# Radial-factor pipeline of the `prepare` phase: edge-length loads prefetched three groups ahead into four buffers, and the hidden-layer matmul issued one group early

A Trainium2 kernel in raw Bass, reviewed for correctness before it was run.

## The reference

~~~python
import numpy as np
import jax
import jax.numpy as jnp
def _softmax(x, axis=-1):
    return jax.nn.softmax(x, axis=axis)
def _gelu(x):
    return jax.nn.gelu(x, approximate=True)
def _silu(x):
    return jax.nn.silu(x)
def _sigmoid(x):
    return jax.nn.sigmoid(x)
def _layernorm(x, axis=-1, eps=1e-05):
    m = jnp.mean(x, axis=axis, keepdims=True)
    v = jnp.var(x, axis=axis, keepdims=True)
    return (x - m) / jnp.sqrt(v + eps)
def _scatter_add(tgt, idx, src, axis=0):
    return tgt.at[idx].add(src)
def _segment_sum(src, seg, n):
    return jax.ops.segment_sum(src, seg, n)
kernel_name = 'mk_gnn_preln_d2_gnn_r32_39b532'
def setup_inputs(seed: int=0):
    np.random.seed(seed)
    _w = jnp.asarray
    def _rec_inputs():
        import jax
        import jax.numpy as jnp
        _gk = jax.random.key(seed)
        x = -0.0003713 + 1 * jax.random.normal(jax.random.fold_in(_gk, 1), (50000, 256), jnp.float32)
        src = jax.random.randint(jax.random.fold_in(_gk, 2), (25000,), 0, 50000, jnp.int32)
        dst = jnp.minimum((50000 * jax.random.uniform(jax.random.fold_in(_gk, 3), (25000,)) ** 2.0).astype(jnp.int32), 49999)
        _o = jnp.argsort(dst, stable=True)
        src = src[_o]
        dst = dst[_o]
        edge_attr_10 = jax.random.uniform(jax.random.fold_in(_gk, 12), (25000, 10), jnp.float32, 0.0, 1)
        edge_attr_4 = 0.00109026 + 0.999989 * jax.random.normal(jax.random.fold_in(_gk, 13), (25000, 4), jnp.float32)
        return (x, src, dst, edge_attr_10, edge_attr_4)
    x, src, dst, edge_attr_10, edge_attr_4 = _rec_inputs()
    def _L0_gnn_setup():
        import jax, jax.numpy as jnp
        import numpy as np
        MUL = 64
        N_NODES = 50000
        N_EDGES = 25000
        NUM_NEIGHBORS = 16.0
        SILU_NORM = 1.679177
        key = jax.random.key(seed)
        ks = jax.random.split(key, 9)
        node_in = jax.random.normal(ks[0], (N_NODES, 4 * MUL), dtype=jnp.float32)
        edge_src = jax.random.randint(ks[1], (N_EDGES,), 0, N_NODES)
        edge_dst = jax.random.randint(ks[2], (N_EDGES,), 0, N_NODES)
        edge_attr = jax.random.normal(ks[3], (N_EDGES, 4), dtype=jnp.float32)
        edge_len_emb = jax.random.uniform(ks[4], (N_EDGES, 10), dtype=jnp.float32)
        w_00_0 = jax.random.normal(ks[5], (MUL, MUL), dtype=jnp.float32)
        w_11_0 = jax.random.normal(ks[6], (MUL, MUL), dtype=jnp.float32)
        w_01_1 = jax.random.normal(ks[7], (MUL, MUL), dtype=jnp.float32)
        w_10_1 = jax.random.normal(ks[8], (MUL, MUL), dtype=jnp.float32)
        kf = jax.random.split(jax.random.fold_in(key, 1), 2)
        fc_w1 = jax.random.normal(kf[0], (10, 64), dtype=jnp.float32)
        fc_w2 = jax.random.normal(kf[1], (64, 1), dtype=jnp.float32)
        return {'node_in': node_in, 'edge_attr': edge_attr, 'edge_len_emb': edge_len_emb, 'w_00_0': w_00_0, 'w_11_0': w_11_0, 'w_01_1': w_01_1, 'w_10_1': w_10_1, 'fc_w1': fc_w1, 'fc_w2': fc_w2, 'edge_src': edge_src, 'edge_dst': edge_dst}
    _L0_gnn_all = _L0_gnn_setup()
    _L0_gnn_in = {k: v for k, v in _L0_gnn_all.items() if k in ('w_00_0', 'w_11_0', 'w_01_1', 'w_10_1', 'fc_w1', 'fc_w2')}
    del _L0_gnn_all
    def _L1_gnn_setup():
        import jax, jax.numpy as jnp
        import numpy as np
        ALPHA = 0.2
        N_NODES, N_EDGES, N_FEAT, N_HID, N_HEADS = (50000, 25000, 256, 32, 8)
        key = jax.random.key(seed)
        k_h, k_w, k_a, k_s, k_d = jax.random.split(key, 5)
        h = jax.random.normal(k_h, (N_NODES, N_FEAT), dtype=jnp.float32)
        W = jax.random.normal(k_w, (N_HEADS, N_FEAT, N_HID), dtype=jnp.float32) * 0.05
        a = jax.random.normal(k_a, (N_HEADS, 2 * N_HID), dtype=jnp.float32) * 0.05
        src = jax.random.randint(k_s, (N_EDGES,), 0, N_NODES, dtype=jnp.int32)
        dst = jax.random.randint(k_d, (N_EDGES,), 0, N_NODES, dtype=jnp.int32)
        return {'h': h, 'W': W, 'a': a, 'src': src, 'dst': dst}
    _L1_gnn_all = _L1_gnn_setup()
    _L1_gnn_in = {k: v for k, v in _L1_gnn_all.items() if k in ('W', 'a')}
    del _L1_gnn_all
    return {'x': x, 'src': src, 'dst': dst, 'edge_attr_10': edge_attr_10, 'edge_attr_4': edge_attr_4, 'L0_gnn_w_00_0': _L0_gnn_in['w_00_0'], 'L0_gnn_w_11_0': _L0_gnn_in['w_11_0'], 'L0_gnn_w_01_1': _L0_gnn_in['w_01_1'], 'L0_gnn_w_10_1': _L0_gnn_in['w_10_1'], 'L0_gnn_fc_w1': _L0_gnn_in['fc_w1'], 'L0_gnn_fc_w2': _L0_gnn_in['fc_w2'], 'L1_gnn_W': _L1_gnn_in['W'], 'L1_gnn_a': _L1_gnn_in['a']}
def reference(x, src, dst, edge_attr_10, edge_attr_4, L0_gnn_w_00_0, L0_gnn_w_11_0, L0_gnn_w_01_1, L0_gnn_w_10_1, L0_gnn_fc_w1, L0_gnn_fc_w2, L1_gnn_W, L1_gnn_a):
    import jax
    import jax.numpy as jnp
    def _L0_gnn_ref(node_in, edge_attr, edge_len_emb, w_00_0, w_11_0, w_01_1, w_10_1, fc_w1, fc_w2, edge_src, edge_dst):
        import jax, jax.numpy as jnp
        import numpy as np
        MUL = 64
        N_NODES = 50000
        N_EDGES = 25000
        NUM_NEIGHBORS = 16.0
        SILU_NORM = 1.679177
        src = node_in[edge_src]
        s0 = src[:, :MUL]
        s1 = src[:, MUL:].reshape(-1, MUL, 3)
        a0 = edge_attr[:, 0:1]
        a1 = edge_attr[:, 1:4]
        alpha = np.float32(1.0 / np.sqrt(2.0 * MUL))
        inv_sqrt3 = np.float32(1.0 / np.sqrt(3.0))
        out0 = alpha * (jnp.einsum('ei,io->eo', s0 * a0, w_00_0) + inv_sqrt3 * jnp.einsum('eim,em,io->eo', s1, a1, w_11_0))
        out1 = alpha * (jnp.einsum('ei,io,em->eom', s0, w_01_1, a1) + jnp.einsum('eim,io->eom', s1 * a0[:, :, None], w_10_1))
        msg_ang = jnp.concatenate([out0, out1.reshape(-1, 3 * MUL)], axis=1)
        h = jax.nn.silu(edge_len_emb @ fc_w1 / np.float32(np.sqrt(10.0))) * np.float32(SILU_NORM)
        msg_rad = h @ fc_w2 / np.float32(np.sqrt(64.0))
        messages = msg_ang * msg_rad
        agg = jax.ops.segment_sum(messages, edge_dst, num_segments=node_in.shape[0])
        return agg / np.float32(np.sqrt(NUM_NEIGHBORS))
    def _L1_gnn_ref(h, W, a, src, dst):
        import jax, jax.numpy as jnp
        import numpy as np
        ALPHA = 0.2
        N_NODES, N_EDGES, N_FEAT, N_HID, N_HEADS = (50000, 25000, 256, 32, 8)
        N = h.shape[0]
        H, _, D = W.shape
        Wh = jnp.einsum('nf,hfd->hnd', h, W)
        a1, a2 = (a[:, :D], a[:, D:])
        s1 = jnp.einsum('hnd,hd->hn', Wh, a1)
        s2 = jnp.einsum('hnd,hd->hn', Wh, a2)
        e = jax.nn.leaky_relu(s1[:, src] + s2[:, dst], ALPHA)
        seg_max = jax.vmap(lambda x: jax.ops.segment_max(x, dst, num_segments=N))(e)
        ex = jnp.exp(e - seg_max[:, dst])
        denom = jax.vmap(lambda x: jax.ops.segment_sum(x, dst, num_segments=N))(ex)
        attn = ex / denom[:, dst]
        msg = attn[:, :, None] * Wh[:, src]
        out = jax.vmap(lambda m: jax.ops.segment_sum(m, dst, num_segments=N))(msg)
        return jnp.transpose(out, (1, 0, 2)).reshape(N, H * D)
    h = jnp.maximum(_layernorm(x, axis=-1), 0.0)
    x = x + _L0_gnn_ref(h, edge_attr_4, edge_attr_10, L0_gnn_w_00_0, L0_gnn_w_11_0, L0_gnn_w_01_1, L0_gnn_w_10_1, L0_gnn_fc_w1, L0_gnn_fc_w2, src, dst)
    h = jnp.maximum(_layernorm(x, axis=-1), 0.0)
    x = x + _L1_gnn_ref(h, L1_gnn_W, L1_gnn_a, src, dst)
    return x
_drawn_inputs = setup_inputs
def setup_inputs(seed=0):
    import zlib
    import numpy as np
    out = dict(_drawn_inputs(seed))
    spreads = {}
    factors = {'L1_gnn_a': 8.0}
    for name, (base, spread) in spreads.items():
        noise = np.random.default_rng([zlib.crc32(name.encode()), seed]).standard_normal(out[name].shape)
        drawn = base * np.exp(spread * noise) if base else spread * noise
        out[name] = jnp.asarray(drawn.astype(out[name].dtype))
    for name, factor in factors.items():
        out[name] = (out[name] * factor).astype(out[name].dtype)
    return out
~~~

## The kernel before

This version passed the check below.

Parts that the change does not touch are left out, as marked.

~~~python
from contextlib import ExitStack
import numpy as np
import concourse.bass as bass
from concourse import mybir
P = 128
NODES, EDGES, FEAT = 50000, 25000, 256
MUL = 64
HEADS, HID = 8, 32
HIDDEN = 64
TILES = -(-EDGES // P)
EPAD = TILES * P
G = 4
NG = TILES // G
HALF = TILES // 2
GE = G * P
FW = FEAT + HEADS
PAD_NODE = NODES
DUMMY = NODES + 1
DUMMY_TILES = 2 * G
OUT_ROWS = DUMMY + DUMMY_TILES * P
SKIP = NODES + 10000
BIG = 1.0e30
EPS = 1e-5
SLOPE = 0.2
LEN_IN = 10
STEPS = 8
RECORD = 2 + 4 + LEN_IN
COPY_ROWS = 1024
COPY_LAST = NODES - (NG - 1) * COPY_ROWS
COPY_RUN = 16
assert TILES % G == 0 and TILES % 2 == 0 and COPY_LAST % COPY_RUN == 0 and 0 < COPY_LAST <= COPY_ROWS
W_SCALE = float(1.0 / np.sqrt(2.0 * MUL) * 1.679177 / np.sqrt(64.0) / np.sqrt(16.0))
W_SCALE_11 = float(W_SCALE / np.sqrt(3.0))
RADIAL_SCALE = float(1.0 / np.sqrt(10.0))
ALU = mybir.AluOpType
ACT = mybir.ActivationFunctionType
AX_X = mybir.AxisListType.X
F32 = mybir.dt.float32
I32 = mybir.dt.int32
SRC, LAST_ROW, FIRST_ROW, DST, END, START, FROM_PREV, FROM_NEXT = range(8)
# ... lines 41 to 43 left out
def wait_apart(eng, ticks, sem, value):
    if not isinstance(value, int) or value > 0:
        eng.wait_ge(sem, value)
        eng.sem_inc(ticks)
def for_groups(eng, depth, body):
    end = (NG - 2) // depth * depth
    for g in range(depth):
# ... lines 51 to 54 left out
    for g in range(end, NG):
        body(g, g % depth, g // depth)
def after(slot, n, depth, by=1):
    return (slot + by) % depth, n + (slot + by) // depth
def there(g):
    return not isinstance(g, int) or g < NG
def over_heads(ap, g=G):
    return ap.unsqueeze(3).broadcast_to([P, g, HEADS, HID])
def tiles_of(g):
    return bass.ds(g * G, G)
def edges_of(g):
    return bass.ds(g * GE, GE)
class Shared:
    pass
def order_edges(nc, io):
    PARTS = 4
    PART = EPAD // PARTS
    with ExitStack() as ctx:
        sb = lambda name, shape, dt=F32: ctx.enter_context(nc.sbuf_tensor(f"order_{name}", shape, dt))
        sem = lambda name: ctx.enter_context(nc.semaphore(f"order_{name}"))
# ... lines 75 to 111 left out
        def _(sp):
            for k in range(2):
                sp.dma_start(seen[:, k], io.dst[k:k + EPAD].rearrange("(h q p) -> q h p", h=2, p=P)).then_inc(seen_in, 16)
            with sp.If(is_unsorted(sp)):
# ... lines 116 to 120 left out
                with sp.Fori(0, TILES) as t:
                    edges = bass.ds(t * P, P)
                    later = bass.ds(t * P + 1, P)
                    sp.dma_start(record[:, 0:1], io.src[edges].unsqueeze(1)).then_inc(record_in, 16)
                    sp.dma_start(record[:, 1:2], io.dst[later].unsqueeze(1)).then_inc(record_in, 16)
                    sp.dma_start(record[:, 2:6].bitcast(F32), io.attr_rows[edges]).then_inc(record_in, 16)
                    sp.dma_start(record[:, 6:RECORD].bitcast(F32), io.lens_rows[edges]).then_inc(record_in, 16)
# ... lines 128 to 132 left out
                sp.dma_start(io.attr_w, whole[:, 2:6].rearrange("(t p) c -> p t c", p=P)).then_inc(working, 16)
                for c in range(LEN_IN):
                    sp.dma_start(io.lens_w[c], whole[:, 6 + c]).then_inc(working, 16)
                for at in (0, EPAD + 1):
                    sp.dma_start(io.dst_w[at:at + 1], io.dst[at:at + 1]).then_inc(working, 16)
                sp.wait_ge(working, 16 * (5 + LEN_IN))
            with sp.Else():
                sp.dma_start(io.src_w, io.src).then_inc(working, 16)
                sp.dma_start(io.dst_w, io.dst).then_inc(working, 16)
                sp.dma_start(io.attr_w, io.attr).then_inc(working, 16)
                sp.dma_start(io.lens_w, io.lens).then_inc(working, 16)
                sp.wait_ge(working, 64)
        @block.gpsimd
        def _(pool):
# ... lines 147 to 151 left out
            with pool.If(is_unsorted(pool)):
                with pool.Fori(0, TILES) as t:
                    wait_apart(pool, ticks, record_in, t * 64 + 64)
                    wait_apart(pool, ticks, ranked, t + 1)
                    pool.indirect_dma_start(io.table, bass.IndirectOffsetOnAxis(ap=rank[:], axis=0), record[:], None,
                                            bounds_check=EPAD - 1, oob_is_err=True).then_inc(sent, 16)
                pool.wait_ge(sent, 16 * TILES)
                pool.sem_inc(table_full)
# ... lines 160 to 162 left out
        def _(pe):
            pe.wait_ge(lower_made, 1)
            pe.wait_ge(checked, 1)
            pe.matmul(io.psum[0:1, 0, 0:1], fell[:], ones[:], start=True, stop=True).then_inc(counted, 1)
        @block.vector
        def _(dve):
# ... lines 169 to 179 left out
            with dve.If(is_unsorted(dve)):
                for c in range(PARTS):
                    dve.wait_ge(part_in, 16 * (c + 1))
                    dve.tensor_scalar(twice[:, c * PART:(c + 1) * PART], part_i[:], 2.0, None, ALU.mult).then_inc(part_used, 1)
                dve.wait_ge(own_in, 16)
                dve.tensor_scalar(own[:], own_i[:], 2.0, None, ALU.mult).then_inc(part_used, 1)
                dve.wait_ge(part_used, PARTS + 1)
                dve.wait_ge(lower_made, 3)
                with dve.Fori(0, TILES) as t:
                    mine = own[:, bass.ds(t, 1)]
                    tile = twice[:, bass.ds(t * P, P)]
                    for c in range(PARTS):
                        dve.tensor_scalar(compared[:], twice[:, c * PART:(c + 1) * PART], mine, 0.0, ALU.is_lt, ALU.add,
                                          accum_out=counts[:, c:c + 1]).then_inc(dve_step, 1)
                        wait_apart(dve, ticks, dve_step, t * STEPS + 3 + c)
                    dve.scalar_tensor_tensor(compared[:, 0:P], tile, mine, lower[:], ALU.is_equal, ALU.mult).then_inc(dve_step, 1)
                    wait_apart(dve, ticks, dve_step, t * STEPS + 3 + PARTS)
                    dve.tensor_reduce(counts[:, PARTS:PARTS + 1], compared[:, 0:P], AX_X, ALU.add).then_inc(dve_step, 1)
                    wait_apart(dve, ticks, dve_step, t * STEPS + 4 + PARTS)
                    dve.tensor_reduce(rank_f[:], counts[:], AX_X, ALU.add).then_inc(dve_step, 1)
                    wait_apart(dve, ticks, dve_step, t * STEPS + 5 + PARTS)
                    dve.tensor_scalar(tile, tile, -1.0, None, ALU.add).then_inc(dve_step, 1)
                    wait_apart(dve, ticks, dve_step, t * STEPS + 6 + PARTS)
                    dve.tensor_copy(rank[:], rank_f[:]).then_inc(ranked, 1)
                    wait_apart(dve, ticks, sent, t * 16 + 16)
            with dve.Else():
                dve.sem_inc(ticks)
def prepare(nc, io, sh):
    with ExitStack() as ctx:
        sb = lambda name, shape, dt=F32: ctx.enter_context(nc.sbuf_tensor(f"prepare_{name}", shape, dt))
        sem = lambda name: ctx.enter_context(nc.semaphore(f"prepare_{name}"))
        raw_place = sb("raw_place", [HALF, 2, P], I32)
        raw = sb("raw", [HALF, 4, 2, P], I32)
        own = sb("own", [HALF, 2, P])
        prv = sb("prv", [HALF, 2, P])
        nxt = sb("nxt", [HALF, 2, P])
        is_first = sb("is_first", [HALF, 2, P])
        is_last = sb("is_last", [HALF, 2, P])
        first_mask = sb("first_mask", [HALF, 2, P])
        last_mask = sb("last_mask", [HALF, 2, P])
        place = sb("place", [HALF, 2, P])
        dummy_i = sb("dummy_i", [HALF, 2, P], I32)
        dummy = sb("dummy", [HALF, 2, P])
        work = sb("work", [HALF, 2, P])
        ends = sb("ends", [HALF, 2, P])
        starts = sb("starts", [HALF, 2, P])
        cols = sb("cols", [HALF, 8, 2, P])
        one = sb("one", [HALF, 2, 1])
        a_all = sb("a_all", [P, HEADS, 2 * HID])
        wprod = sb("wprod", [P, HEADS, HID])
        attr = sb("attr", [P, TILES, 4])
        fc1 = sb("fc1", [LEN_IN, HIDDEN])
        fc2 = sb("fc2", [HIDDEN, 1])
        lens = sb("lens", [LEN_IN, 2, GE])
        hidden = sb("hidden", [HIDDEN, 2, GE])
        zeros = sb("zeros", [P, FEAT])
        edges_in = sem("edges_in")
        weights_in = sem("weights_in")
        lens_in = [sem(f"lens_in{s}") for s in range(2)]
        copied = sem("copied")
        masks_out = sem("masks_out")
        made = sem("made")
        dve_step = sem("dve_step")
        masks_made = sem("masks_made")
        cols_made = sem("cols_made")
        cols_turned = sem("cols_turned")
        hidden_in = sem("hidden_in")
        hidden_done = sem("hidden_done")
        factor_in = sem("factor_in")
        factor_used = sem("factor_used")
        block = ctx.enter_context(nc.Block())
        ps = sh.psum
        @block.sync
        def _(sp):
            for k, shift in enumerate((None, 0, 1, 2)):
                flat = io.src_w if shift is None else io.dst_w[shift:shift + EPAD]
                sp.dma_start(raw[:, k], flat.rearrange("(h q p) -> q h p", h=2, p=P)).then_inc(edges_in, 16)
            sp.dma_start(dummy_i[:], io.spare_rows).then_inc(edges_in, 16)
            sp.dma_start(fc1[:], io.fc_w1).then_inc(weights_in, 16)
            sp.dma_start(fc2[:], io.fc_w2).then_inc(weights_in, 16)
            sp.dma_start(sh.w_a[:], io.w_a.rearrange("(c p) n -> p c n", p=P)).then_inc(weights_in, 16)
            sp.dma_start(sh.w_b[:], io.w_b).then_inc(weights_in, 16)
            sp.dma_start(sh.w_c[:, :, 0:FEAT], io.w_c.rearrange("(c p) n -> p c n", p=P)).then_inc(weights_in, 16)
            sp.dma_start(a_all[:], io.a.partition_broadcast(P)).then_inc(weights_in, 16)
            sp.dma_start(attr[:], io.attr_w).then_inc(weights_in, 16)
            def group(g, slot, n):
                wait_past(sp, hidden_in, g - 1)
                sp.dma_start(lens[:, slot], io.lens_w[:, edges_of(g)]).then_inc(lens_in[slot], 16)
                rows = bass.ds(g * COPY_ROWS, COPY_LAST if isinstance(g, int) and g == NG - 1 else COPY_ROWS)
                sp.dma_start(io.nodes[rows].rearrange("(a b) c -> a (b c)", b=COPY_RUN),
                             io.x[rows].rearrange("(a b) c -> a (b c)", b=COPY_RUN)).then_inc(copied, 16)
            for_groups(sp, 2, group)
            sp.wait_ge(masks_made, 2)
            sp.dma_start(io.first_mask.rearrange("(h q p) -> q h p", h=2, p=P), first_mask[:]).then_inc(masks_out, 16)
            sp.dma_start(io.last_mask.rearrange("(h q p) -> q h p", h=2, p=P), last_mask[:]).then_inc(masks_out, 16)
            sp.wait_ge(made, 3)
            sp.dma_start(io.nodes[PAD_NODE:DUMMY], zeros[0:1]).then_inc(copied, 16)
            sp.dma_start(io.nodes[DUMMY:OUT_ROWS].rearrange("(a p) c -> p a c", p=P),
                         zeros[:].unsqueeze(1).broadcast_to([P, DUMMY_TILES, FEAT])).then_inc(copied, 16)
            sp.wait_ge(copied, 16 * (NG + 2))
            sp.wait_ge(masks_out, 32)
        @block.gpsimd
        def _(pool):
            pool.iota(sh.iota_i[:], [[1, P]], base=0, channel_multiplier=0).then_inc(made, 1)
            pool.iota(raw_place[:], [[0, 2], [1, P]], base=0, channel_multiplier=0).then_inc(made, 1)
            pool.memset(zeros[:], 0.0).then_inc(made, 1)
            pool.memset(sh.ident[:], 0.0).then_inc(made, 1)
            pool.memset(sh.minus_half[:], -0.5).then_inc(made, 1)
            pool.wait_ge(made, 4)
            pool.affine_select(out=sh.ident[:], in_=sh.ident[:], compare_op=ALU.not_equal, fill=1.0, base=0,
                               pattern=[[-1, P]], channel_multiplier=1).then_inc(made, 1)
        @block.vector
        def _(dve):
            steps = [0]
            def chain(ins):
                steps[0] += 1
                ins.then_inc(dve_step, 1)
                dve.wait_ge(dve_step, steps[0])
            dve.wait_ge(made, 5)
            dve.tensor_copy(sh.iota[:], sh.iota_i[:]).then_inc(dve_step, 1)
            dve.tensor_copy(place[:], raw_place[:]).then_inc(dve_step, 1)
            steps[0] += 2
            dve.wait_ge(edges_in, 80)
            dve.tensor_copy(cols[:, SRC], raw[:, 0]).then_inc(dve_step, 1)
            dve.tensor_copy(prv[:], raw[:, 1]).then_inc(dve_step, 1)
            dve.tensor_copy(own[:], raw[:, 2]).then_inc(dve_step, 1)
            steps[0] += 3
            chain(dve.tensor_copy(nxt[:], raw[:, 3]))
            dve.tensor_tensor(is_first[:], own[:], prv[:], ALU.not_equal).then_inc(dve_step, 1)
            dve.tensor_scalar(cols[:, DST], own[:], float(NODES - 1), None, ALU.min).then_inc(dve_step, 1)
            dve.tensor_copy(dummy[:], dummy_i[:]).then_inc(dve_step, 1)
            steps[0] += 3
            chain(dve.tensor_tensor(is_last[:], own[:], nxt[:], ALU.not_equal))
            dve.tensor_scalar(first_mask[:], is_first[:], -BIG, None, ALU.mult).then_inc(masks_made, 1)
            dve.tensor_scalar(last_mask[:], is_last[:], -BIG, None, ALU.mult).then_inc(masks_made, 1)
            chain(dve.tensor_tensor(work[:], own[:], dummy[:], ALU.subtract))
            chain(dve.tensor_tensor(work[:], work[:], is_last[:], ALU.mult))
            chain(dve.tensor_tensor(cols[:, LAST_ROW], work[:], dummy[:], ALU.add))
            chain(dve.scalar_tensor_tensor(work[:], own[:], float(-SKIP), is_first[:], ALU.add, ALU.mult))
            chain(dve.tensor_scalar(cols[:, FIRST_ROW], work[:], float(SKIP), None, ALU.add))
            chain(dve.tensor_scalar(work[:], is_last[:], -999.0, 999.0, ALU.mult, ALU.add))
            chain(dve.tensor_tensor(work[:], work[:], place[:], ALU.add))
            chain(dve.memset(work[:, :, P - 1:P], float(P - 1)))
            for h in range(2):
                chain(dve.tensor_tensor_scan(ends[:, h, ::-1], work[:, h, ::-1], work[:, h, ::-1], 999.0, ALU.min, ALU.min))
            chain(dve.scalar_tensor_tensor(work[:], place[:], 1.0, is_first[:], ALU.add, ALU.mult))
            chain(dve.memset(work[:, :, 0:1], 1.0))
            for h in range(2):
                chain(dve.tensor_tensor_scan(starts[:, h, :], work[:, h, :], work[:, h, :], 0.0, ALU.max, ALU.max))
            chain(dve.tensor_scalar(starts[:], starts[:], -1.0, None, ALU.add))
            chain(dve.tensor_copy(cols[:, END], ends[:]))
            chain(dve.tensor_copy(cols[:, START], starts[:]))
            for col, flag, near, into, at in ((FROM_PREV, is_first, 0, ends, P - 1), (FROM_NEXT, is_last, P - 1, starts, 0)):
                chain(dve.memset(cols[:, col], -1.0))
                chain(dve.tensor_scalar(one[:], flag[:, :, near:near + 1], -1.0, 1.0, ALU.mult, ALU.add))
                chain(dve.scalar_tensor_tensor(one[:], into[:, :, near:near + 1], 1.0, one[:], ALU.add, ALU.mult))
                chain(dve.tensor_scalar(cols[:, col, :, at:at + 1], one[:], -1.0, None, ALU.add))
            dve.tensor_copy(one[:], one[:]).then_inc(cols_made, 1)
            dve.wait_ge(weights_in, 112)
            chain(dve.tensor_scalar(sh.w_a[0:MUL, 0], sh.w_a[0:MUL, 0], W_SCALE, None, ALU.mult))
            chain(dve.tensor_scalar(sh.w_a[MUL:P, 0], sh.w_a[MUL:P, 0], W_SCALE_11, None, ALU.mult))
            chain(dve.tensor_scalar(sh.w_a[:, 1], sh.w_a[:, 1], W_SCALE_11, None, ALU.mult))
            chain(dve.tensor_scalar(sh.w_b[:], sh.w_b[:], W_SCALE, None, ALU.mult))
            for c in range(2):
                wc = sh.w_c[:, c, 0:FEAT].rearrange("p (h d) -> p h d", h=HEADS)
                for k, out in ((0, sh.w_c[:, c, FEAT:FW]), (1, sh.w_dst[:, c])):
                    chain(dve.tensor_tensor(wprod[:], wc, a_all[:, :, k * HID:(k + 1) * HID], ALU.mult))
                    chain(dve.tensor_reduce(out, wprod[:], AX_X, ALU.add))
            for half in range(4):
                dve.wait_ge(cols_turned, half + 1)
                for k in (2 * half, 2 * half + 1):
                    at = k % 2 * TILES
                    dve.tensor_copy(sh.index[k][:], ps[:, half, at:at + TILES])
            def group(g, slot, n):
                dve.wait_ge(factor_in, g + 1)
                dve.tensor_tensor(sh.coef[:, tiles_of(g), :], attr[:, tiles_of(g), :],
                                  ps[:, 6 + slot, 0:G].unsqueeze(2).broadcast_to([P, G, 4]), ALU.mult).then_inc(factor_used, 1)
            for_groups(dve, 2, group)
        @block.tensor
        def _(pe):
            pe.wait_ge(made, 6)
            pe.wait_ge(cols_made, 1)
            for k in range(8):
                for h in range(2):
                    at = (k % 2 * 2 + h) * HALF
                    last = pe.transpose(ps[:, k // 2, at:at + HALF], cols[:, k, h], sh.ident[0:HALF, 0:HALF])
                if k % 2:
                    last.then_inc(cols_turned, 1)
            pe.wait_ge(weights_in, 112)
            def hid(g, slot, n):
                pe.wait_ge(lens_in[slot], n * 16 + 16)
                wait_past(pe, hidden_done, g - 1)
                pe.matmul(ps[0:HIDDEN, 4 + slot, :], fc1[:], lens[:, slot], start=True, stop=True).then_inc(hidden_in, 1)
            def group(g, slot, n):
                hid(g, slot, n)
                pe.wait_ge(hidden_done, g + 1)
                wait_past(pe, factor_used, g - 1)
                for u in range(G):
                    last = pe.matmul(ps[:, 6 + slot, u:u + 1], hidden[:, slot, u * P:(u + 1) * P], fc2[:],
                                     start=True, stop=True)
                last.then_inc(factor_in, 1)
            for_groups(pe, 2, group)
        @block.scalar
        def _(act):
            def group(g, slot, n):
                act.wait_ge(hidden_in, g + 1)
                wait_past(act, factor_in, g - 1)
                act.activation(hidden[:, slot], ps[0:HIDDEN, 4 + slot, :], ACT.Silu, scale=RADIAL_SCALE).then_inc(hidden_done, 1)
            for_groups(act, 2, group)
def start_stats(ctx, nc, depth, phase):
    ln = Shared()
    sb = lambda name, shape, dt=F32: ctx.enter_context(nc.sbuf_tensor(f"{phase}_{name}", shape, dt))
    sem = lambda name: ctx.enter_context(nc.semaphore(f"{phase}_{name}"))
    ln.rows = sb("rows", [P, depth, G, FEAT])
    ln.parts = sb("parts", [P, depth, G, 6])
    ln.mean_var = sb("mean_var", [P, depth, G, 2])
    ln.spare = sb("spare", [P, 1])
    ln.var_eps = sb("var_eps", [P, depth, G])
    ln.rstd = sb("rstd", [P, depth, G])
    ln.rows_in = [sem(f"rows_in{s}") for s in range(depth)]
    ln.parts_done = sem("parts_done")
    ln.mean_done = sem("mean_done")
    ln.var_ready = sem("var_ready")
    ln.rstd_ready = sem("rstd_ready")
    ln.relu_done = sem("relu_done")
    ln.bound = None
    return ln
def norm_relu(dve, ln, out, j, slot, n):
    dve.wait_ge(ln.rows_in[slot], n * 16 * G + 16 * G)
    for u in range(G):
        last = dve.bn_stats(ln.parts[:, slot, u], ln.rows[:, slot, u])
    last.then_inc(ln.parts_done, 1)
    dve.wait_ge(ln.parts_done, j + 1)
    dve.memset(ln.spare[:], 0.0)
    for u in range(G):
        last = dve.bn_aggr(ln.mean_var[:, slot, u], ln.parts[:, slot, u])
    last.then_inc(ln.mean_done, 1)
    dve.wait_ge(ln.mean_done, j + 1)
    wait_past(dve, ln.rstd_ready, j - len(ln.rows_in) + 1)
    dve.tensor_scalar(ln.var_eps[:, slot], ln.mean_var[:, slot, :, 1], EPS, None, ALU.add).then_inc(ln.var_ready, 1)
    for u in range(G):
        last = dve.tensor_scalar(out[:, slot, u], ln.rows[:, slot, u], ln.mean_var[:, slot, u, 0:1], 0.0,
                                 ALU.subtract, ALU.max)
    last.then_inc(ln.relu_done, 1)
def gather_rows(pool, ln, table, index_slot, slot):
    for u in range(G):
        pool.indirect_dma_start(ln.rows[:, slot, u], None, table,
                                bass.IndirectOffsetOnAxis(ap=index_slot[:, u:u + 1], axis=0),
# ... lines 428 to 431 left out
def layer0(nc, io, sh):
    D = 2
    UW = 5 * P
    with ExitStack() as ctx:
        sb = lambda name, shape, dt=F32: ctx.enter_context(nc.sbuf_tensor(f"layer0_{name}", shape, dt))
        sem = lambda name: ctx.enter_context(nc.semaphore(f"layer0_{name}"))
# ... lines 438 to 456 left out
        block = ctx.enter_context(nc.Block())
        ps = sh.psum
        acc = [ps[:, 2 * q:2 * q + 2].rearrange("p a b -> p (a b)")[:, 0:UW] for q in range(2)]
        @block.gpsimd
        def _(pool):
# ... lines 462 to 467 left out
            def group(g, slot, n):
                if there(g + 1):
                    inverse_std(pool, ln, sh, ticks, g + 1, 1 - slot)
                if there(g + 2):
                    gather(g + 2, slot)
                wait_apart(pool, ticks, scattered[slot], n * 16 * G)
# ... lines 474 to 484 left out
            inverse_std(pool, ln, sh, ticks, 0, 0)
            for_groups(pool, D, group)
            for slot in range(D):
                pool.wait_ge(scattered[slot], 16 * G * len(range(slot, NG, D)))
        @block.vector
        def _(dve):
            def products(g, slot):
# ... lines 492 to 494 left out
                dve.tensor_tensor(scaled[:, slot], sh.coef[:, tiles_of(g)],
                                  ln.rstd[:, slot].unsqueeze(2).broadcast_to([P, G, 4]), ALU.mult).then_inc(scaled_done, 1)
                dve.wait_ge(scaled_done, g + 1)
                s0 = ln.rows[:, slot, :, 0:MUL]
# ... lines 499 to 502 left out
                mixed = out[:, :, FEAT:UW].rearrange("p g (m k i) -> p g m k i", m=3, k=2)
                dve.tensor_tensor(out[:, :, 0:MUL], s0, c0.broadcast_to([P, G, MUL]), ALU.mult)
                dve.tensor_tensor(out[:, :, MUL:FEAT].rearrange("p g (i m) -> p g i m", m=3), s1,
                                  c1.unsqueeze(2).broadcast_to([P, G, MUL, 3]), ALU.mult)
                dve.tensor_tensor(mixed[:, :, :, 0], s0.unsqueeze(2).broadcast_to([P, G, 3, MUL]),
                                  c1.unsqueeze(3).broadcast_to([P, G, 3, MUL]), ALU.mult)
                dve.tensor_tensor(mixed[:, :, :, 1], s1.rearrange("p g i m -> p g m i"),
                                  c0.unsqueeze(3).broadcast_to([P, G, 3, MUL]), ALU.mult)
                for k, col in enumerate((END, FROM_PREV)):
                    last = dve.tensor_tensor(sel[:, slot, k], sh.iota[:].unsqueeze(1).broadcast_to([P, G, P]),
                                             sh.index[col][:, tiles_of(g)].unsqueeze(2).broadcast_to([P, G, P]), ALU.is_equal)
                last.then_inc(prod_ready, 1)
            def group(g, slot, n):
                if there(g + 1):
                    norm_relu(dve, ln, ln.rows, g + 1, *after(slot, n, D))
                products(g, slot)
            norm_relu(dve, ln, ln.rows, 0, 0, 0)
            for_groups(dve, D, group)
        @block.tensor
        def _(pe):
            def sum_runs(g, slot, u):
# ... lines 524 to 527 left out
                for c in range(UW // P):
                    last = pe.matmul(acc[u % 2][:, c * P:(c + 1) * P], prod[:, slot, u, c * P:(c + 1) * P],
                                     sel[:, slot, 0, u], start=(c % 4 == 0), stop=True, skip_group_check=True)
                last.then_inc(sum_done, 1)
            def messages(g, slot, u):
                k = g * G + u
                out = ps[:, 4 + u % 2, 0:FEAT]
                vec = out[:, MUL:FEAT].rearrange("p (o m) -> p m o", m=3)
                part = lambda c: summed[:, u % 2, c * P:(c + 1) * P]
                pe.wait_ge(sum_out, k + 1)
                pe.matmul(out[:, 0:MUL], part(0), sh.w_a[:, 0], start=True, stop=False, skip_group_check=True)
                pe.matmul(out[:, 0:MUL], part(1), sh.w_a[:, 1], start=False, stop=False, skip_group_check=True)
                for m in range(3):
# ... lines 541 to 546 left out
                pe.matmul(out, sel[:, slot, 1, u], before, start=False, stop=True,
                          skip_group_check=True).then_inc(msg_done, 1)
            def group(g, slot, n):
                for u in range(G):
# ... lines 551 to 558 left out
        def _(act):
# ... lines 560 to 564 left out
            def group(g, slot, n):
                for u in range(G):
# ... lines 567 to 572 left out
                    act.wait_ge(msg_done, g * G + u + 1)
                    act.activation(msg[:, slot, u], ps[:, 4 + u % 2, 0:FEAT], ACT.Copy).then_inc(msg_out, 1)
            sums_out(0, 0)
            for_groups(act, D, group)
def project(nc, io, sh):
    D = 2
    with ExitStack() as ctx:
        sb = lambda name, shape, dt=F32: ctx.enter_context(nc.sbuf_tensor(f"project_{name}", shape, dt))
        sem = lambda name: ctx.enter_context(nc.semaphore(f"project_{name}"))
# ... lines 582 to 601 left out
        def _(sp):
            def load_mask(g, slot):
                wait_apart(sp, ticks, top_done, g - D + 1)
                sp.dma_start(mask[:, slot], io.first_mask[edges_of(g)].partition_broadcast(HEADS)).then_inc(mask_in[slot], 16)
            def group(g, slot, n):
                if there(g + 1):
                    load_mask(g + 1, 1 - slot)
                wait_apart(sp, ticks, wh_out, (g + 1) * G)
                sp.dma_start(io.wh[edges_of(g)].rearrange("(u p) f -> p u f", p=P), wh[:, slot]).then_inc(wh_stored[slot], 16)
                wait_apart(sp, ticks, top_done, g + 1)
                sp.dma_start(io.top[:, edges_of(g)], top[:, slot]).then_inc(top_stored[slot], 16)
            load_mask(0, 0)
            for_groups(sp, D, group)
# ... lines 615 to 657 left out
        def _(pe):
            def turn(g, slot, u):
# ... lines 660 to 662 left out
                for c in range(2):
                    last = pe.transpose(ps[:, u % 2, c * P:(c + 1) * P], ln.rows[:, slot, u, c * P:(c + 1) * P], sh.ident[:])
                last.then_inc(turn_done, 1)
            def product(g, slot, u):
                k = g * G + u
                pe.wait_ge(turn_out, k + 1)
                wait_past(pe, wh_out, k - 1)
                for c in range(2):
                    last = pe.matmul(ps[:, 2 + u % 2, 0:FW], turned[:, u % 2, c * P:(c + 1) * P], sh.w_c[:, c],
                                     start=(c == 0), stop=(c == 1))
                last.then_inc(wh_done, 1)
            def turn_score(g, slot, u):
                if u == 0:
# ... lines 676 to 694 left out
        def _(act):
            def rows_out(g, u):
                k = g * G + u
                act.wait_ge(turn_done, k + 1)
                wait_past(act, wh_done, k - 1)
                act.activation(turned[:, u % 2], ps[:, u % 2, 0:2 * P], ACT.Copy).then_inc(turn_out, 1)
            def group(g, slot, n):
                for u in range(G):
# ... lines 703 to 711 left out
                    act.activation(wh[:, slot, u], ps[:, 2 + u % 2, 0:FW], ACT.Copy,
                                   scale=ln.rstd[:, slot, u:u + 1]).then_inc(wh_out, 1)
            rows_out(0, 0)
            for_groups(act, D, group)
def layer1(nc, io, sh):
    D = 3
    with ExitStack() as ctx:
        sb = lambda name, shape, dt=F32: ctx.enter_context(nc.sbuf_tensor(f"layer1_{name}", shape, dt))
        sem = lambda name: ctx.enter_context(nc.semaphore(f"layer1_{name}"))
# ... lines 721 to 761 left out
        SCORE_BANK = (2, 3, 6)
# ... lines 763 to 765 left out
        def _(sp):
            def load(j, slot):
                wait_apart(sp, ticks, weighted_ready, j - D + 1)
                edges = edges_of(group_of(j))
# ... lines 770 to 808 left out
        def _(dve):
            def prepare_group(j, slot, n):
# ... lines 811 to 821 left out
                for k, col in enumerate((START, FROM_NEXT)):
                    last = dve.tensor_tensor(sel[:, slot, k], sh.iota[:].unsqueeze(1).broadcast_to([P, G, P]),
                                             sh.index[col][:, tiles_of(group_of(j))].unsqueeze(2).broadcast_to([P, G, P]),
                                             ALU.is_equal)
                last.then_inc(sel_ready, 1)
            def weights(j, slot, n):
                dve.wait_ge(scored, (j + 1) * G)
                dve.wait_ge(wh_in[slot], n * 16 + 16)
                dve.wait_ge(ln.rstd_ready, j + 1)
                dve.tensor_tensor(dst_score[:], scores[slot][:, :, 0:HEADS],
                                  ln.rstd[:, slot].unsqueeze(2).broadcast_to([P, G, HEADS]), ALU.mult).then_inc(score_step, 1)
                dve.wait_ge(score_step, j * 3 + 1)
                dve.tensor_tensor(logit[:, :, 0:HEADS], wh[:, slot, :, FEAT:FW], dst_score[:], ALU.add)
                dve.tensor_tensor(logit[:, :, HEADS:2 * HEADS], scores[slot][:, :, HEADS:2 * HEADS], dst_score[:],
                                  ALU.add).then_inc(score_step, 1)
                dve.wait_ge(score_step, j * 3 + 2)
                dve.scalar_tensor_tensor(leaky[:], logit[:], SLOPE, logit[:], ALU.mult, ALU.max).then_inc(score_step, 1)
                dve.wait_ge(score_step, j * 3 + 3)
                dve.tensor_tensor(below[:, slot], leaky[:, :, 0:HEADS], leaky[:, :, HEADS:2 * HEADS],
                                  ALU.subtract).then_inc(below_ready, 1)
                dve.wait_ge(exp_done, j + 1)
                dve.tensor_tensor(weighted[:, slot, :, 0:FEAT].rearrange("p g (h d) -> p g h d", h=HEADS),
                                  wh[:, slot, :, 0:FEAT].rearrange("p g (h d) -> p g h d", h=HEADS),
                                  over_heads(weighted[:, slot, :, FEAT:FW]), ALU.mult).then_inc(weighted_ready, 1)
            def results(j, slot, n):
                dve.wait_ge(total_out, (j + 1) * G)
# ... lines 848 to 852 left out
                dve.tensor_tensor(result[:, slot].rearrange("p g (h d) -> p g h d", h=HEADS),
                                  total[:, slot, :, 0:FEAT].rearrange("p g (h d) -> p g h d", h=HEADS),
                                  over_heads(inv[:]), ALU.mult).then_inc(result_step, 1)
                dve.wait_ge(result_step, j * 3 + 3)
                dve.tensor_tensor(result[:, slot], result[:, slot], ln.rows[:, slot], ALU.add).then_inc(result_ready, 1)
# ... lines 858 to 865 left out
        def _(pe):
            def turn(j, slot, v):
# ... lines 868 to 871 left out
                for c in range(2):
                    last = pe.transpose(ps[:, v % 2, c * P:(c + 1) * P], normed[:, slot, u, c * P:(c + 1) * P], sh.ident[:])
                last.then_inc(turn_done, 1)
            def score(j, slot, v):
                u = G - 1 - v
# ... lines 877 to 885 left out
            def sum_runs(j, slot, v):
# ... lines 887 to 898 left out
                before = total[:, slot, u + 1] if v else total[:, (slot + 2) % D, 0]
                pe.matmul(out, sel[:, slot, 1, u], before, start=False, stop=True).then_inc(total_done, 1)
            def score_group(j, slot):
                turn(j, slot, 0)
# ... lines 903 to 914 left out
        def _(act):
            def rows_out(j, v):
                k = j * G + v
                act.wait_ge(turn_done, k + 1)
                wait_past(act, scored, k - 1)
                act.activation(turned[:, v % 2], ps[:, v % 2, 0:2 * P], ACT.Copy).then_inc(turn_out, 1)
            def group(j, slot, n):
                act.wait_ge(below_ready, j + 1)
                wait_past(act, total_done, (j - D + 1) * G)
                act.activation(weighted[:, slot, :, FEAT:FW], below[:, slot], ACT.Exp).then_inc(exp_done, 1)
                for v in range(G):
                    if v == 0:
                        wait_past(act, result_ready, j - D + 1)
                    act.wait_ge(total_done, j * G + v + 1)
                    act.activation(total[:, slot, G - 1 - v], ps[:, 4 + v % 2, 0:FW], ACT.Copy).then_inc(total_out, 1)
                if there(j + 1):
                    for v in range(G):
# ... lines 932 to 935 left out
INPUTS = (("x", (NODES, FEAT), F32), ("src", (EPAD,), I32), ("dst", (EPAD + 2,), I32), ("spare_rows", (HALF, 2, P), I32),
# ... lines 937 to 940 left out
def build(nc):
    io, sh = Shared(), Shared()
    (io.x, io.src, io.dst, io.spare_rows, io.attr, io.lens, io.attr_rows, io.lens_rows, io.w_a, io.w_b, io.fc_w1,
     io.fc_w2, io.w_c, io.a) = [nc.dram_tensor(name, shape, dt, kind="ExternalInput").ap() for name, shape, dt in INPUTS]
    io.nodes = nc.dram_tensor("nodes", (OUT_ROWS, FEAT), F32, kind="ExternalOutput").ap()
    io.table = nc.dram_tensor("edge_table", (EPAD, RECORD), I32, kind="Internal").ap()
    io.src_w = nc.dram_tensor("src_work", (EPAD,), I32, kind="Internal").ap()
    io.dst_w = nc.dram_tensor("dst_work", (EPAD + 2,), I32, kind="Internal").ap()
    io.attr_w = nc.dram_tensor("attr_work", (P, TILES, 4), F32, kind="Internal").ap()
    io.lens_w = nc.dram_tensor("lens_work", (LEN_IN, EPAD), F32, kind="Internal").ap()
    io.first_mask = nc.dram_tensor("first_mask_rows", (EPAD,), F32, kind="Internal").ap()
    io.last_mask = nc.dram_tensor("last_mask_rows", (EPAD,), F32, kind="Internal").ap()
    io.wh = nc.dram_tensor("wh_rows", (EPAD, FW), F32, kind="Internal").ap()
    io.top = nc.dram_tensor("top_rows", (HEADS, EPAD), F32, kind="Internal").ap()
    with ExitStack() as ctx:
        sb = lambda name, shape, dt=F32: ctx.enter_context(nc.sbuf_tensor(name, shape, dt))
        sh.psum = io.psum = ctx.enter_context(nc.psum_tensor("psum", [P, 8, 512], F32))
# ... lines 958 to 1003 left out
~~~

## The change

The `prepare` phase computes a radial factor per edge by a load of edge lengths, a matmul with `fc1`, a Silu, a matmul with `fc2` and a multiply into `sh.coef`. The change deepens this pipeline. The sync queue loads `lens` three groups ahead into four slots, each with its own semaphore. The tensor engine issues the hidden matmul of group g+1 before it waits for the Silu of group g, so load latency and Silu time hide behind other work. PSUM and `hidden` stay double-buffered through `slot % 2`, and all four engines now walk the groups at depth 4.

~~~diff
--- before.py
+++ after.py
@@ -229,14 +229,14 @@
         wprod = sb("wprod", [P, HEADS, HID])
         attr = sb("attr", [P, TILES, 4])
         fc1 = sb("fc1", [LEN_IN, HIDDEN])
         fc2 = sb("fc2", [HIDDEN, 1])
-        lens = sb("lens", [LEN_IN, 2, GE])
+        lens = sb("lens", [LEN_IN, 4, GE])
         hidden = sb("hidden", [HIDDEN, 2, GE])
         zeros = sb("zeros", [P, FEAT])
         edges_in = sem("edges_in")
         weights_in = sem("weights_in")
-        lens_in = [sem(f"lens_in{s}") for s in range(2)]
+        lens_in = [sem(f"lens_in{s}") for s in range(4)]
         copied = sem("copied")
         masks_out = sem("masks_out")
         made = sem("made")
         dve_step = sem("dve_step")
@@ -261,15 +261,20 @@
             sp.dma_start(sh.w_b[:], io.w_b).then_inc(weights_in, 16)
             sp.dma_start(sh.w_c[:, :, 0:FEAT], io.w_c.rearrange("(c p) n -> p c n", p=P)).then_inc(weights_in, 16)
             sp.dma_start(a_all[:], io.a.partition_broadcast(P)).then_inc(weights_in, 16)
             sp.dma_start(attr[:], io.attr_w).then_inc(weights_in, 16)
-            def group(g, slot, n):
-                wait_past(sp, hidden_in, g - 1)
+            def load(g, slot):
+                wait_past(sp, hidden_in, g - 3)
                 sp.dma_start(lens[:, slot], io.lens_w[:, edges_of(g)]).then_inc(lens_in[slot], 16)
+            def group(g, slot, n):
+                if there(g + 3):
+                    load(g + 3, (slot + 3) % 4)
                 rows = bass.ds(g * COPY_ROWS, COPY_LAST if isinstance(g, int) and g == NG - 1 else COPY_ROWS)
                 sp.dma_start(io.nodes[rows].rearrange("(a b) c -> a (b c)", b=COPY_RUN),
                              io.x[rows].rearrange("(a b) c -> a (b c)", b=COPY_RUN)).then_inc(copied, 16)
-            for_groups(sp, 2, group)
+            for g in range(3):
+                load(g, g)
+            for_groups(sp, 4, group)
             sp.wait_ge(masks_made, 2)
             sp.dma_start(io.first_mask.rearrange("(h q p) -> q h p", h=2, p=P), first_mask[:]).then_inc(masks_out, 16)
             sp.dma_start(io.last_mask.rearrange("(h q p) -> q h p", h=2, p=P), last_mask[:]).then_inc(masks_out, 16)
             sp.wait_ge(made, 3)
@@ -352,10 +357,10 @@
                     dve.tensor_copy(sh.index[k][:], ps[:, half, at:at + TILES])
             def group(g, slot, n):
                 dve.wait_ge(factor_in, g + 1)
                 dve.tensor_tensor(sh.coef[:, tiles_of(g), :], attr[:, tiles_of(g), :],
-                                  ps[:, 6 + slot, 0:G].unsqueeze(2).broadcast_to([P, G, 4]), ALU.mult).then_inc(factor_used, 1)
-            for_groups(dve, 2, group)
+                                  ps[:, 6 + slot % 2, 0:G].unsqueeze(2).broadcast_to([P, G, 4]), ALU.mult).then_inc(factor_used, 1)
+            for_groups(dve, 4, group)
         @block.tensor
         def _(pe):
             pe.wait_ge(made, 6)
             pe.wait_ge(cols_made, 1)
@@ -368,25 +373,27 @@
             pe.wait_ge(weights_in, 112)
             def hid(g, slot, n):
                 pe.wait_ge(lens_in[slot], n * 16 + 16)
                 wait_past(pe, hidden_done, g - 1)
-                pe.matmul(ps[0:HIDDEN, 4 + slot, :], fc1[:], lens[:, slot], start=True, stop=True).then_inc(hidden_in, 1)
-            def group(g, slot, n):
-                hid(g, slot, n)
+                pe.matmul(ps[0:HIDDEN, 4 + slot % 2, :], fc1[:], lens[:, slot], start=True, stop=True).then_inc(hidden_in, 1)
+            def group(g, slot, n):
+                if there(g + 1):
+                    hid(g + 1, *after(slot, n, 4))
                 pe.wait_ge(hidden_done, g + 1)
                 wait_past(pe, factor_used, g - 1)
                 for u in range(G):
-                    last = pe.matmul(ps[:, 6 + slot, u:u + 1], hidden[:, slot, u * P:(u + 1) * P], fc2[:],
+                    last = pe.matmul(ps[:, 6 + slot % 2, u:u + 1], hidden[:, slot % 2, u * P:(u + 1) * P], fc2[:],
                                      start=True, stop=True)
                 last.then_inc(factor_in, 1)
-            for_groups(pe, 2, group)
+            hid(0, 0, 0)
+            for_groups(pe, 4, group)
         @block.scalar
         def _(act):
             def group(g, slot, n):
                 act.wait_ge(hidden_in, g + 1)
                 wait_past(act, factor_in, g - 1)
-                act.activation(hidden[:, slot], ps[0:HIDDEN, 4 + slot, :], ACT.Silu, scale=RADIAL_SCALE).then_inc(hidden_done, 1)
-            for_groups(act, 2, group)
+                act.activation(hidden[:, slot % 2], ps[0:HIDDEN, 4 + slot % 2, :], ACT.Silu, scale=RADIAL_SCALE).then_inc(hidden_done, 1)
+            for_groups(act, 4, group)
 def start_stats(ctx, nc, depth, phase):
     ln = Shared()
     sb = lambda name, shape, dt=F32: ctx.enter_context(nc.sbuf_tensor(f"{phase}_{name}", shape, dt))
     sem = lambda name: ctx.enter_context(nc.semaphore(f"{phase}_{name}"))
~~~

## The check

The check is the build for the chip, then a run in the instruction-level simulator with its race detector on. The run must end, and the outputs must be finite and agree with the reference within bounds. The ways it can end:

A. it passes
B. a data race: two accesses to the same memory (SBUF, PSUM or DRAM) that nothing orders, a PSUM bank conflict among them
C. a semaphore race: a wait that different increments can meet, or an increment or clear that is not ordered with a wait and can change what the wait sees
D. deadlock or hang: instructions wait on each other for ever, whether the build finds the cycle, the simulator stops, or the run times out
E. NaN or inf turns up in an output or on the way
F. wrong values: finite, but they differ from the reference by more than the check allows
G. a read of memory that was never written or still holds another tile's data, or an access out of bounds
H. the build refuses the kernel: no space, an operand or instruction that the hardware rules do not allow, or a check of the builder such as low-precision accumulation
I. the chip stops the program with an error

## The review, before the run

**Trip structure.** TILES is 196, so NG is 49. `end = (NG - 2) // depth * depth` gives 44 at depth 4. Groups 0..3 are the static head, 4..43 run in the loop, and 44..48 are the static tail. The loop lines of `for_groups` are not shown. The helper already serves depths 2 and 3, and its visible lines are generic in `depth`.

`there` is always true for a dynamic g. The largest loop g is 43, so the lookahead reaches load 46 and hid 44, both valid. In the tail, g=44 loads 47 into slot 3 and g=45 loads 48 into slot 0; g=46 and later load nothing. Loads 0..2 come from the new prologue and load 3 from group 0. Every group is loaded exactly once. `hid(0, 0, 0)` plus `hid(g + 1, ...)` for g=0..47 also gives exactly 49.

**`lens` reuse (write after read).** Slot g%4 was last read by hid(g-4). `hidden_in` reaches g-3 when hid 0..g-4 have completed, and `load` waits `wait_past(sp, hidden_in, g - 3)`. For load 4 the wait is 1, so hid(0) is finished. The bound is exact.

**`lens` read after write.** hid waits `lens_in[slot] >= n * 16 + 16`. `after(3, n, 4)` returns slot 0 and n+1, hence 16(n+2), which is the count after load 4(n+1) on that slot. A second load on a slot is issued only after the hid that awaited the first, so no two in-flight DMAs share a semaphore. The final totals are 208 on slot 0 and 192 on the others, all awaited by PE.

**PSUM banks 4 and 5.** hid(g+1) writes bank 4+(g+1)%2, which ACT last read for group g-1. Its wait is `hidden_done >= g`, and that covers ACT 0..g-1. While ACT reads group g, PE writes the other bank. By the Trainium skill's PSUM page, two engines collide only on the same bank and quadrant, so this overlap is safe. `slot % 2` equals g%2 because 4 is even.

**PSUM banks 6 and 7.** The factor matmuls of group g wait for `factor_used >= g - 1`, so DVE has finished group g-2 on that bank. DVE waits for `factor_in >= g + 1`. Each column is its own start/stop group, so clearing the bank's written-bits costs nothing.

**`hidden`.** ACT(g) overwrites the half that factor(g-2) read, after `wait_past(act, factor_in, g - 1)`. PE reads it after `hidden_done >= g + 1`. The early hid does not touch `hidden`.

**Deadlock.** hid(g+1) needs load g+1, issued at SP group g-2 or in the prologue, and ACT(g-1). ACT(g-1) needs hid(g-1) and factor(g-3), all earlier in PE order. SP group g waits for hid(g-1), whose load was issued long before. Factor(g) needs ACT(g), which needs hid(g), issued in PE group g-1. No cycle exists. `masks_made` and `made` do not depend on this pipeline.

**Start and end.** hid(0) still follows `pe.wait_ge(weights_in, 112)`, which is seven DMAs of 16. `copied` still collects NG+2 DMAs, and only its final total is awaited. The short last copy still keys on static g=48.

**Space.** `lens` grows from 4 KiB to 8 KiB per partition. The phase's own tensors total about 46 KiB, far below the limit. Two more semaphores are small against the 256 on the core, of which some are reserved.

**Numerics.** Operands, scales and matmul order within a group are unchanged.

**Least trust.** The unshown body of `for_groups` and register use in the deeper SP loop, which has four lens loads and four row copies with dynamic addresses. PE in layer1 already unrolls three groups of four tiles with many dynamic waits. The order of wait then DMA in `load`, and of paired waits on PE, repeats forms the earlier version used.

Chances: A 93%, B 2%, C 1%, D 1%, E 0.5%, F 0.5%, G 0.5%, H 1%, I 0.5%.

Forecast: A

## The result

The version passed the check.

## Which parts matter

Each of these was run through the same check:

- the change without its part at lines 238 to 238 (from `lens_in = [sem(f"lens_in{s}") for s in range(2)]`) of the kernel before: was refused by the build ("IndexError: list index out of range /   line 976, in build: prepare(nc, io, sh) /   line 252, in prepare: @block.sync")
- the change without its part at lines 265 to 271 (from `def group(g, slot, n):`) of the kernel before: deadlocked ("DeadlockException: Deadlock detected! / simulate(): machine quiescent with 8 timeline(s) still parked — deadlock: /   core 0 I-469: parked on SemWait { wait: SyncWait { sync_type: semaphore, id: 130, ant_name: Some("prepare_factor_in"), wait_mode: sem_ge_imm, wait_value: Some(2), wait_reg: None }, receive_overhead_ns: 7 }")
- the change without its part at lines 372 to 374 (from `pe.matmul(ps[0:HIDDEN, 4 + slot, :], fc1[:], lens[:, slot], start=True`) of the kernel before: failed with a data race ("RaceCondition: Single-core race (core 0) / WRITE(prepare_lens) without proper synchronization with prior op READ(prepare_lens) which is PE instruction #19, but this WRITE is only synchronized with PE instructions through #18. The current op is SDMA packets on HWDGE queue of SP (qSPDynamicHW) engines 0,1,2,3,4,5,6,7,8,9 (#23 on engine 0). / Prior Instruction I-617 :  PE Matmult wait:S[prepare_lens_in0]>=16 out=[dt.float32@psum_set+2048:[[4096, 64], [1, 512]]] in=[dt.float32@prepare_lens_set:[[2048, 10], [1, 512]], dt.float32@prepare_fc1_set:[[64, 10], [1,")

## Why

The version passed. The places below were the riskiest.

**`lens` slots.** Load g overwrites the slot that the hidden matmul of group g-4 read, and `wait_past(sp, hidden_in, g - 3)` orders them. `hidden_in` reaches g-3 only when groups 0..g-4 have completed, so load 4 waits for 1, which is hid(0). This needs exactly one `hidden_in` increment per group. `wait_past` itself is not printed; it is taken here as a `wait_ge` that is skipped for non-positive constants, as in `wait_apart`.

The run with the `hid` part reverted shows how that count fails. It kept the new `hid(0, 0, 0)` ahead of the loop, but its groups again called `hid(g, slot, n)`, so hid(0) ran twice. `hidden_in` then ran one ahead: the first hid(0) satisfied load 4's wait, while the second could still be reading slot 0.

The tool message agrees. The earlier read waits `S[prepare_lens_in0]>=16` and writes `psum_set+2048`, which is bank 4. The write is synchronized only through PE instruction #18, not #19. If numbering starts at 1, one matmul in `order_edges` and 16 transposes make 17, so #18 and #19 are the two copies of hid(0).

**`lens_in` counts.** PE waits `lens_in[slot] >= n * 16 + 16`, and `after(slot, n, 4)` gives the slot and count of group g+1. Load and wait must walk the slots at the same depth.

With the sync-queue part reverted, SP used only slots 0 and 1. PE issued hid(0), hid(1) and factor(0). Its group 1 then starts with hid(2), which waits for `lens_in[2] >= 16`, and nothing increments that semaphore. Factor(1) stands after hid(2) in PE order, so `factor_in` stays at 1.

DVE's group 1 waits at `dve.wait_ge(factor_in, g + 1)` for 2, the value in the message. ACT also has a wait for 2, in its group 3, but it stops earlier, in group 2, at `hidden_in >= 3`. So DVE waits for PE, and PE waits for a load into slot 2, which SP at depth 2 never issues.

With only two semaphores, the build fails with an IndexError. The prologue's `load(2, 2)` is the first use of `lens_in[2]`.

**PSUM banks 4 and 5.** hid(g+1) reuses the bank that ACT read for group g-1. `wait_past(pe, hidden_done, g - 1)`, called with g+1, waits for g, which covers ACT 0..g-1. PE's own order gives the same bound again, since `pe.wait_ge(hidden_done, g + 1)` of group g-1 has already waited for g before factor(g-1), which precedes hid(g+1). Four is even, so `slot % 2` equals g % 2 on PE, ACT and DVE. Writing `4 + slot` would have sent groups 2 and 3 into banks 6 and 7, which hold the factors. The reverted run contained that too, but stopped at the `lens` race first, so that slip was not shown separately.

**Banks 6 and 7, and `hidden`.** `wait_past(pe, factor_used, g - 1)` and `wait_past(act, factor_in, g - 1)` keep their meaning, because the early hid touches neither buffer.

**Range.** The loop ends at 44, so its largest lookahead is load 46. In the static tail, `there` stops loads after 48.

**Not settled.** No run isolates the `g - 3` bound, the `slot % 2` of ACT or DVE, or the larger `lens` tensor. No timing is shown, so whether the change is faster stays open.

## On a chip

The simulator pass does not show the phase's timing on a chip, nor whether the deeper prefetch hides any latency; nothing shown measures this. A completion count on a chip is only proof of landed data at the full 16 per DMA, as the Trainium skill's page "DMA: Bandwidth & Descriptors" states. The code meets that by giving each `lens` slot its own semaphore and waiting for whole multiples of 16.

## The review in hindsight

The forecast was right. The deciding step was the exact count on the reused buffer: "`hidden_in` reaches g-3 when hid 0..g-4 have completed", together with "Every group is loaded exactly once" and the count of exactly 49 hidden matmuls. The reverted run shows that the second count carries weight: one extra hid(0) is enough to break the `lens` ordering although the wait itself is unchanged.

The check of `after(3, n, 4)` against the load count closed the other serious risk, the mismatch of depths between SP and PE, which deadlocked in the run with SP left at depth 2. The deadlock paragraph followed PE's own instruction order, hid(g+1) before factor(g), and that order explains why `factor_in` stayed at 1 in that run; the cause of the stall was the missing increment of `lens_in[2]`.

The review named the unprinted body of `for_groups` as the place of least trust, which was fair: the passing run covers it, but no line above shows it. No real flaw stands out.

## What to carry to other kernels

When a buffer ring is deepened, check that producer and consumer use the same depth for slots, semaphores and per-slot counts; here, with the producer left at the old depth, the consumer waited for a semaphore that nothing raised. When a stage is issued one trip early, count that the prologue plus the loop runs it once per trip. An extra increment lets a reuse wait pass too soon, though the wait's own line is correct. Keep one semaphore per in-flight DMA slot and wait for the full count.
